# Attention steps: moving the next step's transposes between the two halves of the output projection, with unused semaphores removed

A Trainium2 kernel in raw Bass, reviewed for correctness before it was run.

## The reference

~~~python
import numpy as np
import jax
import jax.numpy as jnp
def _softmax(x, axis=-1):
    return jax.nn.softmax(x, axis=axis)
def _gelu(x):
    return jax.nn.gelu(x, approximate=True)
def _silu(x):
    return jax.nn.silu(x)
def _sigmoid(x):
    return jax.nn.sigmoid(x)
def _layernorm(x, axis=-1, eps=1e-05):
    m = jnp.mean(x, axis=axis, keepdims=True)
    v = jnp.var(x, axis=axis, keepdims=True)
    return (x - m) / jnp.sqrt(v + eps)
def _scatter_add(tgt, idx, src, axis=0):
    return tgt.at[idx].add(src)
def _segment_sum(src, seg, n):
    return jax.ops.segment_sum(src, seg, n)
kernel_name = 'mk_lm_tower_d2_tok_ids1024_r4_fd500e'
def setup_inputs(seed: int=0):
    np.random.seed(seed)
    _w = jnp.asarray
    def _rec_inputs():
        import jax
        import jax.numpy as jnp
        _rk = jax.random.key(seed)
        x = jax.random.randint(jax.random.fold_in(_rk, 1), (4, 512), 0, 31993, jnp.int32)
        return x
    x = _rec_inputs()
    def _L0_tok_setup():
        import jax, jax.numpy as jnp
        import numpy as np
        V, D, CTX, NL = (8000, 256, 512, 2)
        B, T = (4, 512)
        EPS = 1e-05
        def _layer_norm(x, gamma, beta):
            mu = jnp.mean(x, axis=-1, keepdims=True)
            var = jnp.var(x, axis=-1, keepdims=True)
            return gamma * (x - mu) / jnp.sqrt(var + EPS) + beta
        key = jax.random.key(seed)
        ks = jax.random.split(key, 12)
        s = 0.02
        return {'x': jax.random.randint(ks[0], (B, T), 0, V), 'emb': jax.random.normal(ks[1], (V, D), jnp.float32) * s, 'pos': jax.random.normal(ks[2], (CTX, D), jnp.float32) * s, 'wq': jax.random.normal(ks[3], (NL, D, D), jnp.float32) * s, 'wk': jax.random.normal(ks[4], (NL, D, D), jnp.float32) * s, 'wv': jax.random.normal(ks[5], (NL, D, D), jnp.float32) * s, 'wo': jax.random.normal(ks[6], (NL, D, D), jnp.float32) * s, 'wup': jax.random.normal(ks[7], (NL, D, 4 * D), jnp.float32) * s, 'bup': jnp.zeros((NL, 4 * D), jnp.float32), 'wdown': jax.random.normal(ks[8], (NL, 4 * D, D), jnp.float32) * s, 'bdown': jnp.zeros((NL, D), jnp.float32), 'ga': jnp.ones((NL, D), jnp.float32), 'ba': jnp.zeros((NL, D), jnp.float32), 'gm': jnp.ones((NL, D), jnp.float32), 'bm': jnp.zeros((NL, D), jnp.float32)}
    _L0_tok_all = _L0_tok_setup()
    _L0_tok_in = {k: v for k, v in _L0_tok_all.items() if k in ('emb', 'pos', 'wq', 'wk', 'wv', 'wo', 'wup', 'bup', 'wdown', 'bdown', 'ga', 'ba', 'gm', 'bm')}
    del _L0_tok_all
    def _L0_attn_setup():
        import jax, jax.numpy as jnp
        import numpy as np
        B, T, C = (4, 512, 256)
        NUM_HEADS = 16
        OUT_DIM = 256
        HEAD_DIM = OUT_DIM // NUM_HEADS
        key = jax.random.key(seed)
        kx, kk, kq, kv, kp = jax.random.split(key, 5)
        return {'x': jax.random.normal(kx, (B, T, C), dtype=jnp.float32), 'W_key': jax.random.normal(kk, (OUT_DIM, C), dtype=jnp.float32), 'W_query': jax.random.normal(kq, (OUT_DIM, C), dtype=jnp.float32), 'W_value': jax.random.normal(kv, (OUT_DIM, C), dtype=jnp.float32), 'W_proj': jax.random.normal(kp, (OUT_DIM, OUT_DIM), dtype=jnp.float32)}
    _L0_attn_all = _L0_attn_setup()
    _L0_attn_in = {k: v for k, v in _L0_attn_all.items() if k in ('W_key', 'W_query', 'W_value', 'W_proj')}
    del _L0_attn_all
    def _L0_ffn_setup():
        import jax, jax.numpy as jnp
        import numpy as np
        B, S, D, E = (2, 512, 256, 8)
        key = jax.random.key(seed)
        ks = jax.random.split(key, 5)
        x = jax.random.normal(ks[0], (B, S, D), dtype=jnp.float32)
        router_w = jax.random.normal(ks[1], (E, D), dtype=jnp.float32) * 0.02
        router_b = jnp.zeros((E,), dtype=jnp.float32)
        expert_w = jax.random.normal(ks[2], (E, D, D), dtype=jnp.float32) * 0.02
        expert_b = jnp.zeros((E, D), dtype=jnp.float32)
        return {'x': x, 'router_w': router_w, 'router_b': router_b, 'expert_w': expert_w, 'expert_b': expert_b}
    _L0_ffn_all = _L0_ffn_setup()
    _L0_ffn_in = {k: v for k, v in _L0_ffn_all.items() if k in ('router_w', 'router_b', 'expert_w', 'expert_b')}
    del _L0_ffn_all
    def _L1_attn_setup():
        import math
        import jax, jax.numpy as jnp
        import numpy as np
        EMB = 256
        HEADS = 16
        HEAD_DIM = EMB // HEADS
        def _srms_norm(x, eps=1e-12):
            dtype = x.dtype
            xf = x.astype(jnp.float32)
            scale = 1.0 / math.sqrt(x.shape[-1])
            n = jnp.linalg.norm(xf * scale, axis=-1, keepdims=True)
            return (xf / jnp.maximum(n, eps)).astype(dtype)
        key = jax.random.key(seed)
        ks = jax.random.split(key, 6)
        b, l = (4, 1024)
        x = jax.random.normal(ks[0], (b, l, EMB), dtype=jnp.float32)
        std = math.sqrt(2.0 / (EMB + EMB))
        Wq = jax.random.normal(ks[1], (EMB, EMB), dtype=jnp.float32) * std
        Wk = jax.random.normal(ks[2], (EMB, EMB), dtype=jnp.float32) * std
        Wv = jax.random.normal(ks[3], (EMB, EMB), dtype=jnp.float32) * std
        Wu = jax.random.normal(ks[4], (EMB, EMB), dtype=jnp.float32) * std
        Wo = jax.random.normal(ks[5], (EMB, EMB), dtype=jnp.float32) * std
        return {'x': x, 'Wq': Wq, 'Wk': Wk, 'Wv': Wv, 'Wu': Wu, 'Wo': Wo}
    _L1_attn_all = _L1_attn_setup()
    _L1_attn_in = {k: v for k, v in _L1_attn_all.items() if k in ('Wq', 'Wk', 'Wv', 'Wu', 'Wo')}
    del _L1_attn_all
    def _L1_ffn_setup():
        import jax, jax.numpy as jnp
        import numpy as np
        D_MODEL = 256
        D_FF = 512
        NUM_EXPERTS = 16
        TOP_K = 2
        CAPACITY_FACTOR = 1.25
        BATCH, SEQ = (4, 512)
        key = jax.random.key(seed)
        k0, k1, k2, k3 = jax.random.split(key, 4)
        x = jax.random.normal(k0, (BATCH, SEQ, D_MODEL), jnp.float32)
        gate_w = jax.random.normal(k1, (NUM_EXPERTS, D_MODEL), jnp.float32) / np.float32(np.sqrt(D_MODEL))
        w1 = jax.random.normal(k2, (NUM_EXPERTS, D_MODEL, D_FF), jnp.float32) / np.float32(np.sqrt(D_MODEL))
        w2 = jax.random.normal(k3, (NUM_EXPERTS, D_FF, D_MODEL), jnp.float32) / np.float32(np.sqrt(D_FF))
        return {'x': x, 'gate_w': gate_w, 'w1': w1, 'w2': w2}
    _L1_ffn_all = _L1_ffn_setup()
    _L1_ffn_in = {k: v for k, v in _L1_ffn_all.items() if k in ('gate_w', 'w1', 'w2')}
    del _L1_ffn_all
    return {'x': x, 'L0_tok_emb': _L0_tok_in['emb'], 'L0_tok_pos': _L0_tok_in['pos'], 'L0_tok_wq': _L0_tok_in['wq'], 'L0_tok_wk': _L0_tok_in['wk'], 'L0_tok_wv': _L0_tok_in['wv'], 'L0_tok_wo': _L0_tok_in['wo'], 'L0_tok_wup': _L0_tok_in['wup'], 'L0_tok_bup': _L0_tok_in['bup'], 'L0_tok_wdown': _L0_tok_in['wdown'], 'L0_tok_bdown': _L0_tok_in['bdown'], 'L0_tok_ga': _L0_tok_in['ga'], 'L0_tok_ba': _L0_tok_in['ba'], 'L0_tok_gm': _L0_tok_in['gm'], 'L0_tok_bm': _L0_tok_in['bm'], 'L0_attn_W_key': _L0_attn_in['W_key'], 'L0_attn_W_query': _L0_attn_in['W_query'], 'L0_attn_W_value': _L0_attn_in['W_value'], 'L0_attn_W_proj': _L0_attn_in['W_proj'], 'L0_ffn_router_w': _L0_ffn_in['router_w'], 'L0_ffn_router_b': _L0_ffn_in['router_b'], 'L0_ffn_expert_w': _L0_ffn_in['expert_w'], 'L0_ffn_expert_b': _L0_ffn_in['expert_b'], 'L1_attn_Wq': _L1_attn_in['Wq'], 'L1_attn_Wk': _L1_attn_in['Wk'], 'L1_attn_Wv': _L1_attn_in['Wv'], 'L1_attn_Wu': _L1_attn_in['Wu'], 'L1_attn_Wo': _L1_attn_in['Wo'], 'L1_ffn_gate_w': _L1_ffn_in['gate_w'], 'L1_ffn_w1': _L1_ffn_in['w1'], 'L1_ffn_w2': _L1_ffn_in['w2']}
def reference(x, L0_tok_emb, L0_tok_pos, L0_tok_wq, L0_tok_wk, L0_tok_wv, L0_tok_wo, L0_tok_wup, L0_tok_bup, L0_tok_wdown, L0_tok_bdown, L0_tok_ga, L0_tok_ba, L0_tok_gm, L0_tok_bm, L0_attn_W_key, L0_attn_W_query, L0_attn_W_value, L0_attn_W_proj, L0_ffn_router_w, L0_ffn_router_b, L0_ffn_expert_w, L0_ffn_expert_b, L1_attn_Wq, L1_attn_Wk, L1_attn_Wv, L1_attn_Wu, L1_attn_Wo, L1_ffn_gate_w, L1_ffn_w1, L1_ffn_w2):
    import jax
    import jax.numpy as jnp
    def _L0_tok_ref(x, emb, pos, wq, wk, wv, wo, wup, bup, wdown, bdown, ga, ba, gm, bm):
        import jax, jax.numpy as jnp
        import numpy as np
        V, D, CTX, NL = (8000, 256, 512, 2)
        B, T = (4, 512)
        EPS = 1e-05
        def _layer_norm(x, gamma, beta):
            mu = jnp.mean(x, axis=-1, keepdims=True)
            var = jnp.var(x, axis=-1, keepdims=True)
            return gamma * (x - mu) / jnp.sqrt(var + EPS) + beta
        Bx, Tx = x.shape
        d_model = emb.shape[-1]
        inv_sqrt_d = 1.0 / jnp.sqrt(jnp.asarray(d_model, jnp.float32))
        h = emb[x] + pos[:Tx][None, :, :]
        causal = jnp.tril(jnp.ones((Tx, Tx), bool))
        neg_inf = jnp.asarray(-jnp.inf, h.dtype)
        n_layers = wq.shape[0]
        for l in range(n_layers):
            residual = h
            q = h @ wq[l]
            k = h @ wk[l]
            v = h @ wv[l]
            wei = jnp.einsum('btd,bsd->bts', q, k) * inv_sqrt_d
            wei = jnp.where(causal[None], wei, neg_inf)
            attn = jax.nn.softmax(wei, axis=-1)
            out = jnp.einsum('bts,bsd->btd', attn, v)
            z = out @ wo[l]
            h = _layer_norm(residual + z, ga[l], ba[l])
            m = jax.nn.relu(h @ wup[l] + bup[l]) @ wdown[l] + bdown[l]
            h = _layer_norm(h + m, gm[l], bm[l])
        return h
    def _L0_attn_ref(x, W_key, W_query, W_value, W_proj):
        import jax, jax.numpy as jnp
        import numpy as np
        B, T, C = (4, 512, 256)
        NUM_HEADS = 16
        OUT_DIM = 256
        HEAD_DIM = OUT_DIM // NUM_HEADS
        b, t, c = x.shape
        h, hd = (NUM_HEADS, HEAD_DIM)
        inv_sqrt_c = c ** (-0.5)
        def proj(W):
            return jnp.einsum('btc,oc->bto', x, W).reshape(b, t, h, hd).transpose(0, 2, 1, 3) * inv_sqrt_c
        k = proj(W_key)
        q = proj(W_query)
        v = proj(W_value)
        scores = jnp.einsum('bhqd,bhkd->bhqk', q, k) * hd ** (-0.5)
        causal = jnp.tril(jnp.ones((t, t), dtype=bool))
        scores = jnp.where(causal, scores, -jnp.inf)
        weight = jax.nn.softmax(scores, axis=-1)
        out = jnp.einsum('bhqk,bhkd->bhqd', weight, v)
        out = out.transpose(0, 2, 1, 3).reshape(b, t, h * hd)
        out = jnp.einsum('bto,po->btp', out, W_proj) * W_proj.shape[-1] ** (-0.5)
        return out
    def _L0_ffn_ref(x, router_w, router_b, expert_w, expert_b):
        import jax, jax.numpy as jnp
        import numpy as np
        B, S, D, E = (2, 512, 256, 8)
        logits = jnp.einsum('bsd,ed->bse', x, router_w) + router_b
        probs = jax.nn.softmax(logits, axis=-1)
        weights = jnp.max(probs, axis=-1)
        top1 = jnp.argmax(probs, axis=-1)
        y_all = jnp.einsum('bsd,eod->bseo', x, expert_w) + expert_b
        y = jnp.take_along_axis(y_all, top1[:, :, None, None], axis=2)[:, :, 0, :]
        out = y * weights[:, :, None]
        return out
    def _L1_attn_ref(x, Wq, Wk, Wv, Wu, Wo):
        import math
        import jax, jax.numpy as jnp
        import numpy as np
        EMB = 256
        HEADS = 16
        HEAD_DIM = EMB // HEADS
        def _srms_norm(x, eps=1e-12):
            dtype = x.dtype
            xf = x.astype(jnp.float32)
            scale = 1.0 / math.sqrt(x.shape[-1])
            n = jnp.linalg.norm(xf * scale, axis=-1, keepdims=True)
            return (xf / jnp.maximum(n, eps)).astype(dtype)
        b, l, d = x.shape
        h, hd = (HEADS, HEAD_DIM)
        scale = math.sqrt(hd)
        def proj(W):
            return jnp.einsum('bld,ed->ble', x, W).reshape(b, l, h, hd).transpose(0, 2, 1, 3)
        q = jax.nn.relu(proj(Wq)) / scale
        k = jax.nn.relu(proj(Wk)) / scale
        v = proj(Wv)
        u = jax.nn.silu(proj(Wu))
        kv = jnp.einsum('bhlk,bhlv->bhkv', k, v)
        out = jnp.einsum('bhlk,bhkv->bhlv', q, kv)
        out = _srms_norm(out) * u
        out = out.transpose(0, 2, 1, 3).reshape(b, l, d)
        return jnp.einsum('bld,ed->ble', out, Wo)
    def _L1_ffn_ref(x, gate_w, w1, w2):
        import jax, jax.numpy as jnp
        import numpy as np
        D_MODEL = 256
        D_FF = 512
        NUM_EXPERTS = 16
        TOP_K = 2
        CAPACITY_FACTOR = 1.25
        BATCH, SEQ = (4, 512)
        B, S, d = x.shape
        T = B * S
        E, K = (NUM_EXPERTS, TOP_K)
        capacity = int(CAPACITY_FACTOR * T * K / E)
        xf = x.reshape(T, d)
        logits = xf @ gate_w.T
        probs = jax.nn.sigmoid(logits)
        top_vals, sel = jax.lax.top_k(probs, K)
        weights = top_vals / (top_vals.sum(-1, keepdims=True) + 1e-06)
        flat_sel = sel.reshape(-1)
        onehot = jax.nn.one_hot(flat_sel, E, dtype=jnp.int32)
        ranks = jnp.take_along_axis(jnp.cumsum(onehot, axis=0), flat_sel[:, None], axis=1)[:, 0] - 1
        valid = ranks < capacity
        sentinel = E * capacity
        slot = jnp.where(valid, flat_sel * capacity + ranks, sentinel)
        x_rep = jnp.repeat(xf, K, axis=0)
        padded = jnp.zeros((sentinel + 1, d), xf.dtype).at[slot].set(x_rep)
        padded = padded[:sentinel].reshape(E, capacity, d)
        h = jax.nn.gelu(jnp.einsum('ecd,edf->ecf', padded, w1), approximate=False)
        out_padded = jnp.einsum('ecf,efd->ecd', h, w2).reshape(sentinel, d)
        gathered = out_padded[jnp.minimum(slot, sentinel - 1)]
        gathered = jnp.where(valid[:, None], gathered, jnp.zeros((), xf.dtype))
        out = (gathered * weights.reshape(-1)[:, None]).reshape(T, K, d).sum(axis=1)
        return out.reshape(B, S, d)
    h = _L0_tok_ref(x, L0_tok_emb, L0_tok_pos, L0_tok_wq, L0_tok_wk, L0_tok_wv, L0_tok_wo, L0_tok_wup, L0_tok_bup, L0_tok_wdown, L0_tok_bdown, L0_tok_ga, L0_tok_ba, L0_tok_gm, L0_tok_bm)
    h = h + _L0_attn_ref(_layernorm(h, axis=-1), L0_attn_W_key, L0_attn_W_query, L0_attn_W_value, L0_attn_W_proj)
    h = h + _L0_ffn_ref(_layernorm(h, axis=-1), L0_ffn_router_w, L0_ffn_router_b, L0_ffn_expert_w, L0_ffn_expert_b)
    h = h + _L1_attn_ref(_layernorm(h, axis=-1), L1_attn_Wq, L1_attn_Wk, L1_attn_Wv, L1_attn_Wu, L1_attn_Wo)
    h = h + _L1_ffn_ref(_layernorm(h, axis=-1), L1_ffn_gate_w, L1_ffn_w1, L1_ffn_w2)
    return h
_drawn_inputs = setup_inputs
def setup_inputs(seed=0):
    import zlib
    import numpy as np
    out = dict(_drawn_inputs(seed))
    spreads = {'L0_tok_bup': (0.0, 0.1),
     'L0_tok_bdown': (0.0, 0.1),
     'L0_tok_ga': (1.0, 0.2),
     'L0_tok_ba': (0.0, 0.1),
     'L0_tok_gm': (1.0, 0.2),
     'L0_tok_bm': (0.0, 0.1),
     'L0_ffn_router_b': (0.0, 0.1),
     'L0_ffn_expert_b': (0.0, 0.1)}
    factors = {'L0_tok_wq': 3.809, 'L0_tok_wk': 3.368}
    for name, (base, spread) in spreads.items():
        noise = np.random.default_rng([zlib.crc32(name.encode()), seed]).standard_normal(out[name].shape)
        drawn = base * np.exp(spread * noise) if base else spread * noise
        out[name] = jnp.asarray(drawn.astype(out[name].dtype))
    for name, factor in factors.items():
        out[name] = (out[name] * factor).astype(out[name].dtype)
    return out
~~~

## The kernel before

This version passed the check below.

Parts that the change does not touch are left out, as marked.

~~~python
from contextlib import ExitStack
import concourse.bass as bass
from concourse import mybir
F32 = mybir.dt.float32
FR = mybir.dt.float32r
BF16 = mybir.dt.bfloat16
I32 = mybir.dt.int32
U32 = mybir.dt.uint32
ALU = mybir.AluOpType
ACT = mybir.ActivationFunctionType
AX = mybir.AxisListType
P = 128
B, T, D = 4, 512, 256
TT = T // P
NT = B * TT
KD = D // P
VOCAB = 8000
LAYERS = 2
FF = 4 * D
KF = FF // P
HEADS, HD = 16, 16
E8 = 8
E16, TOPK, DFF = 16, 2, 512
KE = DFF // P
CAP = int(1.25 * B * T * TOPK / E16)
SLOTS = E16 * CAP
CAP_TILES = [(0, 128), (128, 128), (256, CAP - 256)]
ZEROINGS = SLOTS // 256
LAST = CAP - 256
EPS = 1e-5
MH_SCALE = -(D ** -1.0) * HD ** -0.5
FAR = 1e30
STAGES = ["attn", "mlp", "attn", "mlp", "heads", "top1", "linear", "route"]
SEQ = [(s, b) for s in range(6) for b in range(B)] + [(6, 0), (6, 1), (7, 0), (6, 2), (7, 1), (6, 3), (7, 2), (7, 3)]
STEPS = len(SEQ)
LAST_LINEAR = SEQ.index((6, B - 1))
ITEMS = {"attn": TT, "heads": HEADS * TT}
BESIDE = [u for u in range(STEPS - 1) if SEQ[u][0] == 7]
def norm_order():
    out = list(range(STEPS))
    for u in BESIDE[:-1]:
        out[u], out[u + 1] = out[u + 1], out[u]
    return out
NORM_ORDER = norm_order()
def linear_next(u):
    return u + 2 < STEPS and SEQ[u + 2][0] == 6
def stage_of(u):
    return STAGES[SEQ[u][0]]
def batch_of(u):
    return SEQ[u][1]
def layer_of(u):
    return SEQ[u][0] // 2
def last_step(u):
    return SEQ.index((SEQ[u][0] - 1, batch_of(u)))
def same_next(u):
    return u + 1 < STEPS and stage_of(u + 1) == stage_of(u)
def same_last(u):
    return u > 0 and stage_of(u - 1) == stage_of(u)
def prep_keys(u):
    if u >= STEPS:
        return []
    s = stage_of(u)
    keys = ["T0", "T1"]
    if s == "attn":
        keys += ["q0", "q1", "k0", "k1", "v0", "v1"]
    if s == "heads":
        keys += [f"{n}{c}" for n in "qk" for c in range(HEADS // 4)] + ["v0", "v1"]
    if s == "linear":
        keys += ["q0", "q1"] + [f"kv{t}" for t in range(TT)] + ["g0", "g1"]
    return [(u, k) for k in keys]
def beside_keys(u):
    turned, nxt = prep_keys(u + 1), prep_keys(u + 2) if linear_next(u) else []
    return nxt[:5] + turned + nxt[5:6] + [(u + 1, "gate")] + nxt[6:]
def step_keys(u):
    s = stage_of(u)
    own = lambda *names: [(u, n) for n in names]
    nxt = prep_keys(u + 1)
    if s == "attn":
        return nxt[:2] + own("z0", "z1") + nxt[2:]
    if s == "heads":
        end = lambda x: [(x, n) for n in ("r1", "z0", "z1")]
        return (end(u - 1) if same_last(u) else []) + nxt[:6] + own("r0") + nxt[6:] + ([] if same_next(u) else end(u))
    if s == "mlp":
        return own(*[f"up{m}" for m in range(KF)]) + own("z0") + nxt[:2] + own("z1") + nxt[2:]
    if s == "top1":
        return own("gate") + nxt + own("mT", "b0", "b1")
    if s == "linear" and u + 1 not in BESIDE:
        return own("kvm", "o0", "o1") + nxt + own("T2", "T3", "z0", "z1")
    if s == "linear":
        late = [] if linear_next(u) else prep_keys(u + 2)
        return own("kvm", "o0", "o1") + beside_keys(u) + own("T2", "T3", "z0", "z1") + [(u + 1, "rank")] + late
    return [] if u in BESIDE else own("gate", "rank")
def ring_plan():
    plan, used, bank = {}, [0, 0], 1
    for u in range(-1, STEPS):
        for key in prep_keys(0) if u < 0 else step_keys(u):
            bank = 0 if u >= 0 and stage_of(u) == "heads" else 1 - bank
            plan[key] = (len(plan), bank, used[bank])
            used[bank] += 1
    return plan, used
RING, RING_USES = ring_plan()
BANK1_USES = next(before for order, bank, before in sorted(RING.values()) if bank and order > RING[(4 * B, "r0")][0])
def first_item(u):
    return sum(ITEMS.get(stage_of(x), 0) for x in range(u))
def groups_of(u):
    if stage_of(u) == "attn":
# ... lines 107 to 118 left out
Y_FIRST = 5
YS = TT * E8 // 2
def weight_chunks():
    out = []
    qkv = lambda name, l, w, last: [(name, l, kk, w, "proj", kk * w, last) for kk in range(KD)]
    for l in range(LAYERS):
        out += qkv("attn_qkv", l, 3 * D, (l * B + B - 5, "v1") if l == 0 else (B - 1, "v1"))
        last = (2 * B - 1, "up7"), (2 * B - 1, "z1")
        out += [("wup", l, kk, FF, "wide", kk * FF, last[0]) for kk in range(KD)]
        out += [("wdown", l, i, 4 * D, "wide", KD * FF + i * 4 * D, last[1]) for i in range(2)]
    out += qkv("heads_qk", None, 4 * D, (3 * B - 1, "v1"))
    out += [("heads_v", None, 0, KD * D, "values", 0, (3 * B - 1, "z1"))]
    out += [("top1_t", None, i, 4 * D, "wide", i * 4 * D, (4 * B - 1, "z1")) for i in range(4)]
    out += qkv("lin_qkvu", None, 4 * D, (5 * B - 1, "v1"))
    return out
CHUNKS = weight_chunks()
SPLIT_AFTER = {"vector": {-1: [0, 1], 0: [2, 3], 1: [4, 5]},
               "gpsimd": {4: [6, 7], 8: [8, 9], 9: [10, 11], 12: [12, 13, 14], 18: [15, 16], 19: [17, 18], 20: [19, 20]}}
BASE = 16512
LATE = 15
SPLIT_BY = {("attn", 0): 2, ("up", 0): 4, ("down", 0): 6, ("attn", 1): 8, ("up", 1): 10, ("down", 1): 12,
            "heads": 15, "top1": 19, "linear": 21}
PAIRS = HEADS * TT // 2
NORM_AT = 8
AHEAD = 3
def in_body(u):
    if stage_of(u - 1) == "attn" and same_last(u - 1) or stage_of(u - 1) == "mlp":
        return True
    return stage_of(u - 2) == "heads" or u == 4 * B + 1 or stage_of(u - 2) == stage_of(u) == "top1"
def opening(u):
    return [] if same_last(u) else range(2 * AHEAD)
def ahead_of(u, k):
    i = 2 * (k + AHEAD)
    if i < 2 * PAIRS:
        return [(u, i), (u, i + 1)]
    return [(u + 1, i - 2 * PAIRS), (u + 1, i - 2 * PAIRS + 1)] if same_next(u) else []
def tower_kernel(nc, a):
    ctx = ExitStack()
    with ctx:
# ... lines 158 to 167 left out
        def sem(name):
            return ctx.enter_context(nc.semaphore(name))
# ... lines 170 to 257 left out
        cnt = sb("cnt", [P, NT, E16], BF16)
        total = sb("total", [P, B, E16], BF16)
        wk = sb("wk", [P, TOPK, NT])
        slot_s = sb("slot_s", [P, TOPK, NT], U32)
        slot_g = idf[:, :, :].bitcast(U32)
        assert at[0] <= nc.sbuf_usable_end, at[0]
        ring = [ctx.enter_context(nc.psum_tensor(f"ring{i}", [P, T], F32)) for i in range(2)]
        s_bank = [ctx.enter_context(nc.psum_tensor(f"s_bank{i}", [P, T], F32)) for i in range(3)] + [ring[1]]
        pt_bank = [ctx.enter_context(nc.psum_tensor(f"pt_bank{i}", [P, T], F32)) for i in range(2)]
        o_bank = ctx.enter_context(nc.psum_tensor("o_bank", [P, T], F32))
        o_pair = [o_bank, s_bank[2]]
        up_bank = [s_bank[0], s_bank[1], s_bank[2], o_bank]
        y_bank = s_bank[0:3] + pt_bank + [o_bank]
        slots_x = nc.dram_tensor("slots_x", (SLOTS, D), F32, kind="Internal").ap()
        slots_y = nc.dram_tensor("slots_y", (SLOTS, D), F32, kind="Internal").ap()
        ids_in, pos_in, id_ready, const_p, const_v = sem("ids_in"), sem("pos_in"), sem("id_ready"), sem("const_p"), sem("const_v")
        emb_in = [sem(f"emb_in{b}") for b in range(B)]
        w_in = {n: sem(f"w_{n}") for n in ("out", "rows", "upb", "gates")}
        raw_in = [sem("raw_in0"), sem("raw_in1")]
        w_hi, w_split = sem("w_hi"), sem("w_split")
        gates_split = sem("gates_split")
        mh_part = sem("mh_part")
        xT_hi = sem("xT_hi")
        hid_hi, hid_split = sem("hid_hi"), sem("hid_split")
        zeroed = sem("zeroed")
        stats_ready, sd_ready, dve_step, norm_mid = sem("stats_ready"), sem("sd_ready"), sem("dve_step"), sem("norm_mid")
        xn_dve, xn_pool = sem("xn_dve"), sem("xn_pool")
        xn_turned = sem("xn_turned")
        pool_step = sem("pool_step")
        ring_full = sem("ring_full")
        ring_drained = [sem("ring_drained0"), sem("ring_drained1")]
        xT_read = sem("xT_read")
        qk_read = sem("qk_read")
        s_full, masked, exped, inverted, widened = sem("s_full"), sem("masked"), sem("exped"), sem("inverted"), sem("widened")
        pt_full = sem("pt_full")
        pt_drained = [sem("pt_drained0"), sem("pt_drained1")]
        av_done, o_full, o_drained, z_done = sem("av_done"), sem("o_full"), sem("o_drained"), sem("z_done")
        resid = sem("resid")
        odd_cleared = sem("odd_cleared")
        y_full, y_taken = sem("y_full"), sem("y_taken")
        gates, gexp, gmask = sem("gates"), sem("gexp"), sem("gmask")
        lin_step, lin_sd, lin_out, lin_act = sem("lin_step"), sem("lin_sd"), sem("lin_out"), sem("lin_act")
        counts, totals = sem("counts"), sem("totals")
        slots_set, kept = sem("slots_set"), sem("kept")
        scattered = sem("scattered")
        w1_in, w2_in, xe_in, ye_out = ([sem(f"w1_in{i}") for i in range(2)], [sem(f"w2_in{i}") for i in range(2)],
                                       [sem(f"xe_in{i}") for i in range(2)], [sem(f"ye_out{i}") for i in range(2)])
        e_turned, e_xhi, e_xT, e_up, e_gelu, e_hhi, e_hT, e_down, e_y = (sem(n) for n in (
            "e_turned", "e_xhi", "e_xT", "e_up", "e_gelu", "e_hhi", "e_hT", "e_down", "e_y"))
        w1_hi, w1_split, w2_hi, w2_split = sem("w1_hi"), sem("w1_split"), sem("w2_hi"), sem("w2_split")
        got_in = [sem(f"got_in{i}") for i in range(NT // 2)]
        mixed, mixed0, out_sent = sem("mixed"), sem("mixed0"), sem("out_sent")
        block = ctx.enter_context(nc.Block())
        def ring_free(eng, key):
            _, bank, before_it = RING[key]
            if before_it:
                eng.wait_ge(ring_drained[bank], before_it)
            return ring[bank]
        def filled(eng, key):
            eng.wait_ge(ring_full, RING[key][0] + 1)
        def ring_ready(eng, key):
            filled(eng, key)
            return ring[RING[key][1]]
        def ring_empty(key):
            return ring_drained[RING[key][1]]
        def drained(eng, key):
            eng.wait_ge(ring_drained[RING[key][1]], RING[key][2] + 1)
        def item_slot(u, i):
            return prob[:, (first_item(u) + i) % 8, :]
# ... lines 327 to 359 left out
        def _(sync):
# ... lines 361 to 386 left out
            for i, w in enumerate((a["L0_tok_wo"][0], a["L0_tok_wo"][1], a["heads_proj"], a["lin_o_t"])):
                sync.dma_start(out_w[:, i, :, :], w.rearrange("(k p) n -> p k n", p=P)).then_inc(w_in["out"], 16)
            for m in range(LAYERS):
                for i, n in enumerate(("bdown", "ga", "ba", "gm", "bm")):
                    sync.dma_start(rows[:, m, i, :], a[f"L0_tok_{n}"][m:m + 1, :].to_broadcast([P, D]))\
                        .then_inc(w_in["rows"], 16)
            sync.dma_start(up_b[:, :, :], a["bup_cols"]).then_inc(w_in["upb"], 16)
            sync.dma_start(gates_raw[:, :, :], a["gates_t"].rearrange("(k p) n -> p k n", p=P)).then_inc(w_in["gates"], 16)
            sync.dma_start(gate8_b[:, :], a["router_b"].to_broadcast([P, E8])).then_inc(w_in["gates"], 16)
            sync.dma_start(expert_b[:, :], a["L0_ffn_expert_b"]).then_inc(w_in["gates"], 16)
            for c in range(2, 6):
                load_chunk(c)
# ... lines 399 to 460 left out
        def _(pool):
# ... lines 462 to 493 left out
            def affine(u):
                p = u % 2
                l, r = ((u // B - 1) // 2, 1 if u // B % 2 == 1 else 3)
                if u == B:
                    pool.wait_ge(w_in["rows"], 160)
                pool.wait_ge(norm_mid, u - B + 1)
                row = lambda i: rows[:, l, i:i + 1, :].to_broadcast([P, TT, D])
                step(pool.tensor_tensor(out=xn[:, p, :, :], in0=xn[:, p, :, :], in1=row(r), op=ALU.mult))
                settle()
                pool.tensor_tensor(out=xn[:, p, :, :], in0=xn[:, p, :, :], in1=row(r + 1), op=ALU.add).then_inc(xn_pool, 1)
            for u in range(STEPS):
                if stage_of(u) == "heads":
# ... lines 506 to 509 left out
                if u == 3 * B + 1:
                    pool.wait_ge(av_done, first_group(4 * B))
                    pool.wait_ge(w_split, LATE)
                    pool.memset(v[:, :, :, :], 0.0).then_inc(odd_cleared, 1)
# ... lines 514 to 517 left out
                if stage_of(u) == "route":
                    b = batch_of(u)
                    filled(pool, (5 * B - 1, "z1"))
                    for x in [u] if u < STEPS - 2 else [u, u + 1] if u == STEPS - 2 else []:
                        pool.wait_ge(xn_dve, xn_count(x))
                        y = batch_of(x)
                        pool.tensor_copy(xf[:, y * TT:(y + 1) * TT, :], xn[:, x % 2, :, :]).then_inc(kept, 1)
                    pool.wait_ge(kept, b + 1)
                    if b == 0:
# ... lines 527 to 559 left out
        def _(pe):
# ... lines 561 to 566 left out
            def split_chain(out, pairs):
# ... lines 568 to 570 left out
                return ins
            def project(u, key):
                p, s, l = u % 2, stage_of(u), layer_of(u)
                k = key[1]
# ... lines 575 to 614 left out
            def prep(u):
                for key in prep_keys(u):
                    project(u, key)
            def scores(u, i):
                _, g, e, qt, j = items_of(u)[i]
# ... lines 620 to 641 left out
            def weigh(u, i, o_use):
# ... lines 643 to 648 left out
                if stage_of(u) == "attn" and o_use > 1:
                    pe.wait_ge(o_drained, o_use - 1)
                elif stage_of(u) == "heads" and qt == 0 and e == 0:
                    pe.wait_ge(o_drained, o_use)
                if stage_of(u) == "attn":
                    for c in range(KD):
                        for kt in range(qt + 1):
                            ins = mm(o_pair[qt % 2][:, c * P:(c + 1) * P], v[:, p, kt, c * P:(c + 1) * P],
                                     probT[:, m % 2, 0, kt * P:(kt + 1) * P], kt == 0, kt == qt)
                else:
                    vals = vodd if e else v
                    for kt in range(qt + 1):
                        for j in range(4):
                            c0 = g * P + 32 * j
                            ins = mm(o_bank[32 * j:32 * j + 32, qt * P:(qt + 1) * P], vals[:, p, kt, c0:c0 + 32],
                                     probT[:, m % 2, j, kt * P:(kt + 1) * P], e == 0 and kt == 0, e == 1 and kt == qt,
                                     tile_position=(0, 32 * j))
                ins.then_inc(av_done, 1)
            def widths(u, g):
                bank = ring_free(pe, (u, f"r{g}"))
                pe.wait_ge(widened, KD * batch_of(u) + g + 1)
                for qt in range(TT):
                    ins = pe.transpose(bank[:, qt * P:(qt + 1) * P], hinv_wide[:, g, qt * P:(qt + 1) * P], ident[:, :])
                ins.then_inc(ring_full, 1)
            def out_half(u, w, x):
                bank = ring_free(pe, (u, f"z{x}"))
                for t in range(2):
                    tt = 2 * x + t
                    ins = chain(bank[:, t * D:(t + 1) * D], [(oT[:, c, tt * P:(tt + 1) * P], w[:, c, :]) for c in range(KD)])
                ins.then_inc(ring_full, 1)
            def oT_stands(u):
                drained(pe, (u, "r0"))
                drained(pe, (u, "r1"))
            def out_proj(u, w):
                if u == 0:
                    pe.wait_ge(w_in["out"], 64)
                for x in range(2):
                    out_half(u, w, x)
            def linear_products(u):
                p = u % 2
                for k in ("q0", "q1", "kv0", "kv1", "kv2", "kv3", "g0", "g1"):
                    drained(pe, (u, k))
                bank = ring_free(pe, (u, "kvm"))
                for c in range(KD):
                    ins = chain(bank[:, c * P:(c + 1) * P],
                                [(lin_k[:, p, t, c * P:(c + 1) * P], v[:, p, t, c * P:(c + 1) * P]) for t in range(TT)])
                ins.then_inc(ring_full, 1)
                drained(pe, (u, "kvm"))
                for x in range(2):
                    bank = ring_free(pe, (u, f"o{x}"))
                    for t in range(2):
                        tt = 2 * x + t
                        for c in range(KD):
                            ins = mm(bank[:, t * D + c * P:t * D + (c + 1) * P], qk[:, 0, p, c, tt * P:(tt + 1) * P],
                                     kvm[:, p, c, :], True, True)
                    ins.then_inc(ring_full, 1)
            def linear_out(u):
                for c in range(KD):
                    bank = ring_free(pe, (u, f"T{2 + c}"))
                    pe.wait_ge(lin_out, batch_of(u) + 1)
                    for t in range(TT):
                        ins = pe.transpose(bank[:, t * P:(t + 1) * P], lin_y[:, u % 2, t, c * P:(c + 1) * P], ident[:, :])
                    ins.then_inc(ring_full, 1)
                drained(pe, (u, "T2"))
                drained(pe, (u, "T3"))
                out_proj(u, out_w[:, 3])
            def route_gate(u):
                drained(pe, (u, "T0"))
# ... lines 717 to 728 left out
                    pe.wait_ge(totals, b)
                for t in range(TT):
                    tt = b * TT + t
                    ins = chain(bank[:, t * E16:(t + 1) * E16],
                                [(before[:, :], cnt[:, tt, :])] + [(ones_b[:, :], cnt[:, y, :]) for y in range(b * TT, tt)]
                                + ([(ones_b[:, :], total[:, b, :])] if b else []))
                ins.then_inc(ring_full, 1)
            o_uses = 0
            pe.wait_ge(const_p, 2)
            prep(0)
            for u in range(STEPS):
                s, p, l = stage_of(u), u % 2, layer_of(u)
                n0, m0 = first_item(u), first_group(u)
                if s == "attn":
                    if not same_last(u):
                        for key in prep_keys(u)[2:]:
                            drained(pe, key)
                        for i in range(TT):
                            scores(u, i)
                    else:
                        drained(pe, (u, "v0"))
                        drained(pe, (u, "v1"))
                    for i in range(TT):
                        turn(u, i)
                        if i:
                            weigh(u, i - 1, o_uses)
                            o_uses += 1
                    for key in prep_keys(u + 1)[:2]:
                        project(u + 1, key)
                    weigh(u, TT - 1, o_uses)
                    o_uses += 1
                    pe.wait_ge(o_drained, o_uses)
                    out_proj(u, out_w[:, l])
                    for key in prep_keys(u + 1)[2:]:
                        if key[1] == "v1":
                            for k in ("q0", "q1", "k0", "k1"):
                                drained(pe, (u + 1, k))
                            for i in range(TT):
                                scores(u + 1, i)
                        project(u + 1, key)
                elif s == "heads":
                    if not same_last(u):
                        for key in prep_keys(u)[2:]:
                            drained(pe, key)
                    else:
                        drained(pe, (u, "v0"))
                        drained(pe, (u, "v1"))
                    nxt = prep_keys(u + 1)
                    if not same_last(u):
                        pe.wait_ge(o_drained, o_uses)
                    for i in opening(u):
                        scores(u, i)
                    for k in range(PAIRS):
                        for x, i in ahead_of(u, k):
                            if x > u and i == 0:
                                for key in prep_keys(x)[2:-2]:
                                    drained(pe, key)
                            scores(x, i)
                        turn(u, 2 * k)
                        turn(u, 2 * k + 1)
# ... lines 789 to 792 left out
                        if same_last(u):
# ... lines 794 to 800 left out
                            if k in (4, 6):
                                out_half(u - 1, out_w[:, 2], k // 2 - 2)
                        if k >= 7 and k % 2 == 1 and nxt:
                            project(u + 1, nxt.pop(0))
                        if k == 18:
                            widths(u, 0)
                    if not same_next(u):
                        weigh(u, PAIRS // 2 - 1, o_uses)
                        o_uses += 1
                        widths(u, 1)
                        oT_stands(u)
                        pe.wait_ge(masked, n0 + 2 * PAIRS)
                        out_proj(u, out_w[:, 2])
                elif s == "mlp":
                    drained(pe, (u, "T0"))
# ... lines 816 to 825 left out
                    for x in range(2):
# ... lines 827 to 835 left out
                        ins.then_inc(ring_full, 1)
                        for key in prep_keys(u + 1)[2:] if x else prep_keys(u + 1)[:2]:
                            project(u + 1, key)
                elif s == "top1":
                    drained(pe, (u, "T0"))
                    drained(pe, (u, "T1"))
                    if batch_of(u) == 0:
                        pe.wait_ge(w_in["gates"], 48)
                        pe.wait_ge(gates_split, 2)
                    bank = ring_free(pe, (u, "gate"))
# ... lines 846 to 850 left out
                    if not same_last(u):
                        pe.wait_ge(masked, n0)
                        for x in range(2):
                            pe.wait_ge(pt_drained[x], n0 // 2)
                        pe.wait_ge(o_drained, o_uses)
                    def expert_pair(i):
                        t, e, n = i // (E8 // 2), i % (E8 // 2), YS * batch_of(u) + i
# ... lines 858 to 949 left out
        def _(act):
# ... lines 951 to 953 left out
            def root(u, w):
                n = first_norm(u) + w
                act.wait_ge(stats_ready, n + 1)
                act.activation(sd[:, n % 2, :], mv[:, n % 2, :, 1], ACT.Sqrt, bias=eps_c[:, 0:1]).then_inc(sd_ready, 1)
            def take(u, key):
                p, s, k = u % 2, stage_of(u), key[1]
                if k[0] == "T":
# ... lines 961 to 1000 left out
            def copy_item(u, i):
# ... lines 1002 to 1006 left out
                if mm >= 2:
                    act.wait_ge(av_done, mm - 1)
                act.activation(probT[:, mm % 2, j, 0:(qt + 1) * P], pt_bank[n % 2][:, 0:(qt + 1) * P], ACT.Copy)\
                    .then_inc(pt_drained[n % 2], 1)
            def o_take(u, g):
                act.wait_ge(av_done, first_group(u) + 8 * g + 8)
                filled(act, (last_out(u), "z1"))
                act.activation(oT[:, g, :], o_bank[:, :], ACT.Copy).then_inc(o_drained, 1)
            def choice_exp(u):
                act.wait_ge(gates, B + batch_of(u) + 1)
# ... lines 1017 to 1020 left out
            for u in range(STEPS):
# ... lines 1022 to 1058 left out
                elif s == "mlp":
                    if u == B:
                        act.wait_ge(w_in["upb"], 16)
                    for m in range(KF):
                        key = (u, f"up{m}")
                        n = hidden_before(u) + m
                        if m == 0:
                            act.wait_ge(av_done, first_group(u))
                        if n >= 4:
                            act.wait_ge(hid_split, n - 3)
# ... lines 1069 to 1082 left out
                elif s == "linear":
# ... lines 1084 to 1091 left out
                    for key in prep_keys(u + 1)[:4] if not beside else (beside_keys(u) if linear_next(u) else prep_keys(u + 1))[:4]:
                        take(key[0], key)
                    act.wait_ge(lin_step, batch_of(u) + 1)
                    act.activation(srms[:, 1, :, :], srms[:, 0, :, :], ACT.Sqrt, scale=1.0 / HD).then_inc(lin_sd, 1)
                    if not beside:
                        for key in prep_keys(u + 1)[4:]:
                            take(u + 1, key)
                    elif linear_next(u):
                        for key in beside_keys(u)[4:]:
                            if key[1] == "g0":
                                act.wait_ge(lin_out, batch_of(u) + 1)
                            if key[1] != "gate":
                                take(key[0], key)
# ... lines 1105 to 1157 left out
        def _(dve):
# ... lines 1159 to 1238 left out
            def front(u):
                if u >= STEPS:
                    return
                if u < B:
# ... lines 1243 to 1245 left out
                    if u == 0:
                        dve.wait_ge(pos_in, 16)
                    dve.tensor_tensor(out=xn[:, p, :, :], in0=h[:, b * TT:(b + 1) * TT, :], in1=pos, op=ALU.add).then_inc(xn_dve, 1)
                    return
                for n in range(4 * norms_of(u) - 2):
                    norm_part(u, n)
            def take(u, key):
                p, s, k = u % 2, stage_of(u), key[1]
                if k[0] == "T":
# ... lines 1255 to 1303 left out
            def copy_item(u, i):
# ... lines 1305 to 1307 left out
                if mm >= 2:
                    dve.wait_ge(av_done, mm - 1)
                dve.tensor_copy(probT[:, mm % 2, j, 0:(qt + 1) * P], pt_bank[n % 2][:, 0:(qt + 1) * P]).then_inc(pt_drained[n % 2], 1)
            def residual(u, base, parts=(0, 1)):
                b, p = batch_of(u), u % 2
                for x in parts:
# ... lines 1314 to 1316 left out
                    if stage_of(u) == "attn":
                        step(dve.scalar_tensor_tensor(out=h[:, r.start, :], in0=bank[:, 0:D], scalar=rinv[:, p, 2 * x:2 * x + 1],
                                                      in1=xn[:, p, 2 * x, :], op0=ALU.mult, op1=ALU.add))
                        dve.scalar_tensor_tensor(out=h[:, r.start + 1, :], in0=bank[:, D:2 * D],
                                                 scalar=rinv[:, p, 2 * x + 1:2 * x + 2], in1=xn[:, p, 2 * x + 1, :],
                                                 op0=ALU.mult, op1=ALU.add).then_inc(ring_empty(key), 1)
                        continue
                    src = xn[:, p, 2 * x:2 * x + 2, :] if base == "xn" else h[:, r, :]
                    dve.tensor_tensor(out=h[:, r, :], in0=bank[:, :].rearrange("p (t d) -> p t d", t=2), in1=src, op=ALU.add)\
                        .then_inc(ring_empty(key), 1)
                    if stage_of(u) == "mlp":
                        if u == B:
                            dve.wait_ge(w_in["rows"], 160)
                        drained(dve, key)
                        step(dve.tensor_tensor(out=h[:, r, :], in0=h[:, r, :],
                                               in1=rows[:, layer_of(u), 0:1, :].to_broadcast([P, 2, D]), op=ALU.add))
            def first_of(dst, vals, top, width):
                t1 = ga_[:, 4, :, 0:width]
# ... lines 1335 to 1341 left out
                step(dve.tensor_reduce(m, t1, AX.X, ALU.max))
                settle()
                step(dve.tensor_tensor(out=dst, in0=t1, in1=wide(m), op=ALU.is_equal))
                settle()
            def o_take(u, qt):
                dve.wait_ge(av_done, first_group(u) + qt + 1)
                dve.tensor_copy(oT[:, :, qt * P:(qt + 1) * P],
                                o_pair[qt % 2][:, 0:D].rearrange("p (c q) -> p c q", c=KD))\
                    .then_inc(o_drained, 1)
            def attention(u):
                if not same_last(u):
                    for i in range(TT):
                        mask_item(u, i)
                dve.wait_ge(exped, first_item(u) + TT)
                step(dve.reciprocal(rinv[:, u % 2, :], rsum[:, u % 2, :]))
                copy_item(u, 1)
                if same_last(u) and norms_of(u + 1):
                    norm_part(u + 1, 0)
                o_take(u, 0)
                if same_last(u):
                    if norms_of(u + 1):
                        norm_part(u + 1, 1)
                    else:
                        front(u + 1)
                o_take(u, 1)
                copy_item(u, 3)
                o_take(u, 2)
                for key in prep_keys(u + 1)[:2]:
                    take(u + 1, key)
                o_take(u, 3)
                settle()
                residual(u, "xn")
                for key in prep_keys(u + 1)[2:]:
                    if key[1] == "v1":
                        for i in range(TT):
                            mask_item(u + 1, i)
                    take(u + 1, key)
            def divide(u, g):
                key = (u, f"r{g}")
                bank = ring_ready(dve, key)
                dve.wait_ge(o_drained, LAYERS * B * TT + KD * batch_of(u) + g + 1)
                dve.tensor_tensor(out=oT[:, g, :], in0=bank[:, :], in1=oT[:, g, :], op=ALU.mult)\
                    .then_inc(ring_empty(key), 1)
            def many_heads(u):
                nxt = prep_keys(u + 1)
                for i in opening(u):
                    mask_item(u, i)
                for k in range(PAIRS):
                    for x, i in ahead_of(u, k):
                        mask_item(x, i)
                    copy_item(u, 2 * k + 1)
                    if same_last(u):
                        if k == 3:
                            divide(u - 1, 1)
                        if k in (5, 7):
                            residual(u - 1, "h", [k // 2 - 2])
                    if k == 19:
                        divide(u, 0)
                    if k >= 7 and k % 2 == 1 and nxt:
                        take(u + 1, nxt.pop(0))
                    if not same_last(u) and k < 6:
                        norm_part(u + 1, k)
                    if k >= NORM_AT and k % 2 == NORM_AT % 2 and (k - NORM_AT) // 2 < 4 * norms_of(u + 2) - 2:
                        norm_part(u + 2, (k - NORM_AT) // 2)
                    if k in (14, 30):
                        g = k // 16
                        dve.wait_ge(exped, first_item(u) + 32 * g + 32)
                        if batch_of(u) or g:
                            dve.wait_ge(widened, KD * batch_of(u) + g)
                        dve.reciprocal(hinv[:, g, :], hsum[:, g, :]).then_inc(inverted, 1)
                if not same_next(u):
                    divide(u, 1)
                    residual(u, "h")
            def feed_forward(u):
                n = hidden_before(u)
# ... lines 1417 to 1434 left out
                if u == 4 * B - 2:
                    norm_part(u + 2, 2)
                    norm_part(u + 2, 3)
                residual(u, "xn", [0])
                for key in prep_keys(u + 1)[:2]:
                    take(u + 1, key)
                residual(u, "xn", [1])
                for key in prep_keys(u + 1)[2:]:
                    take(u + 1, key)
            def wide(y, n):
                return y.unsqueeze(2).to_broadcast([P, TT, n])
            def top1(u):
                b, p = batch_of(u), u % 2
                if b == 0:
                    dve.wait_ge(w_in["gates"], 48)
                key = (u, "gate")
                bank = ring_ready(dve, key)
# ... lines 1452 to 1487 left out
            def linear(u):
# ... lines 1489 to 1509 left out
                settle()
                dve.tensor_reduce(srms[:, 0, :, :], heads(sq), AX.X, ALU.add).then_inc(lin_step, 1)
                if beside:
                    prep(u + 1)
                step(dve.tensor_tensor(out=gated, in0=o, in1=gate_u[:, p, :, :], op=ALU.mult))
                dve.wait_ge(lin_sd, b + 1)
                step(dve.tensor_scalar(srms[:, 2, :, :], srms[:, 1, :, :], 1e-12, None, ALU.max))
                settle()
                step(dve.reciprocal(srms[:, 0, :, :], srms[:, 2, :, :]))
                settle()
                dve.tensor_tensor(out=heads(lin_y[:, p, :, :]), in0=heads(gated),
                                  in1=srms[:, 0, :, :].unsqueeze(3).to_broadcast([P, TT, HEADS, HD]), op=ALU.mult)\
                    .then_inc(lin_out, 1)
                if not beside:
                    residual(u, "h")
# ... lines 1525 to 1620 left out
            for u in range(STEPS):
# ... lines 1622 to 1625 left out
                if u == 1:
                    dve.wait_ge(w_in["gates"], 48)
                    dve.tensor_copy(gates_hl[:, 0, :, :], gates_raw[:, :, :]).then_inc(gates_split, 1)
                    dve.wait_ge(gates_split, 1)
# ... lines 1630 to 1687 left out
def kernel(**inputs):
# ... lines 1689 to 1712 left out
    for name, array in arrays.items():
        sent[f"in_{name}"] = np.ascontiguousarray(array)
        a[name] = nc.dram_tensor(f"in_{name}", array.shape, mybir.dt.from_np(array.dtype), kind="ExternalInput").ap()
    a["out"] = nc.dram_tensor("out_0_dram", (B, T, D), F32, kind="ExternalOutput").ap()
# ... lines 1717 to 1720 left out
~~~

## The change

In the second attention layer, and in the last step of the first, the transposes T0 and T1 of the next step's normed input move from before the last weighting matmul to between the two output-projection halves. This gives the normalisation more time and fills PE while the first half is drained. The ring plan, the PE program and the DVE program all take the new order from one predicate, `late_turn`. The wait for the output weights moves to the place where they are first read, and semaphores no longer needed are dropped.

~~~diff
--- before.py
+++ after.py
@@ -55,8 +55,10 @@
 def same_next(u):
     return u + 1 < STEPS and stage_of(u + 1) == stage_of(u)
 def same_last(u):
     return u > 0 and stage_of(u - 1) == stage_of(u)
+def late_turn(u):
+    return layer_of(u) > 0 or not same_next(u)
 def prep_keys(u):
     if u >= STEPS:
         return []
     s = stage_of(u)
@@ -75,9 +77,9 @@
     s = stage_of(u)
     own = lambda *names: [(u, n) for n in names]
     nxt = prep_keys(u + 1)
     if s == "attn":
-        return nxt[:2] + own("z0", "z1") + nxt[2:]
+        return (own("z0") + nxt[:2] + own("z1") if late_turn(u) else nxt[:2] + own("z0", "z1")) + nxt[2:]
     if s == "heads":
         end = lambda x: [(x, n) for n in ("r1", "z0", "z1")]
         return (end(u - 1) if same_last(u) else []) + nxt[:6] + own("r0") + nxt[6:] + ([] if same_next(u) else end(u))
     if s == "mlp":
@@ -281,23 +283,19 @@
         hid_hi, hid_split = sem("hid_hi"), sem("hid_split")
         zeroed = sem("zeroed")
         stats_ready, sd_ready, dve_step, norm_mid = sem("stats_ready"), sem("sd_ready"), sem("dve_step"), sem("norm_mid")
         xn_dve, xn_pool = sem("xn_dve"), sem("xn_pool")
-        xn_turned = sem("xn_turned")
         pool_step = sem("pool_step")
         ring_full = sem("ring_full")
         ring_drained = [sem("ring_drained0"), sem("ring_drained1")]
-        xT_read = sem("xT_read")
-        qk_read = sem("qk_read")
         s_full, masked, exped, inverted, widened = sem("s_full"), sem("masked"), sem("exped"), sem("inverted"), sem("widened")
         pt_full = sem("pt_full")
         pt_drained = [sem("pt_drained0"), sem("pt_drained1")]
-        av_done, o_full, o_drained, z_done = sem("av_done"), sem("o_full"), sem("o_drained"), sem("z_done")
-        resid = sem("resid")
+        av_done, o_drained = sem("av_done"), sem("o_drained")
         odd_cleared = sem("odd_cleared")
         y_full, y_taken = sem("y_full"), sem("y_taken")
         gates, gexp, gmask = sem("gates"), sem("gexp"), sem("gmask")
-        lin_step, lin_sd, lin_out, lin_act = sem("lin_step"), sem("lin_sd"), sem("lin_out"), sem("lin_act")
+        lin_step, lin_sd, lin_out = sem("lin_step"), sem("lin_sd"), sem("lin_out")
         counts, totals = sem("counts"), sem("totals")
         slots_set, kept = sem("slots_set"), sem("kept")
         scattered = sem("scattered")
         w1_in, w2_in, xe_in, ye_out = ([sem(f"w1_in{i}") for i in range(2)], [sem(f"w2_in{i}") for i in range(2)],
@@ -679,10 +677,8 @@
             def oT_stands(u):
                 drained(pe, (u, "r0"))
                 drained(pe, (u, "r1"))
             def out_proj(u, w):
-                if u == 0:
-                    pe.wait_ge(w_in["out"], 64)
                 for x in range(2):
                     out_half(u, w, x)
             def linear_products(u):
                 p = u % 2
@@ -752,14 +748,20 @@
                         turn(u, i)
                         if i:
                             weigh(u, i - 1, o_uses)
                             o_uses += 1
-                    for key in prep_keys(u + 1)[:2]:
+                    turned_keys = prep_keys(u + 1)[:2]
+                    for key in [] if late_turn(u) else turned_keys:
                         project(u + 1, key)
                     weigh(u, TT - 1, o_uses)
                     o_uses += 1
                     pe.wait_ge(o_drained, o_uses)
-                    out_proj(u, out_w[:, l])
+                    if u == 0:
+                        pe.wait_ge(w_in["out"], 64)
+                    out_half(u, out_w[:, l], 0)
+                    for key in turned_keys if late_turn(u) else []:
+                        project(u + 1, key)
+                    out_half(u, out_w[:, l], 1)
                     for key in prep_keys(u + 1)[2:]:
                         if key[1] == "v1":
                             for k in ("q0", "q1", "k0", "k1"):
                                 drained(pe, (u + 1, k))
@@ -1365,13 +1367,17 @@
                         front(u + 1)
                 o_take(u, 1)
                 copy_item(u, 3)
                 o_take(u, 2)
-                for key in prep_keys(u + 1)[:2]:
+                turned_keys = prep_keys(u + 1)[:2]
+                for key in [] if late_turn(u) else turned_keys:
                     take(u + 1, key)
                 o_take(u, 3)
                 settle()
-                residual(u, "xn")
+                residual(u, "xn", [0])
+                for key in turned_keys if late_turn(u) else []:
+                    take(u + 1, key)
+                residual(u, "xn", [1])
                 for key in prep_keys(u + 1)[2:]:
                     if key[1] == "v1":
                         for i in range(TT):
                             mask_item(u + 1, i)
~~~

## The check

The check is the build for the chip, then a run in the instruction-level simulator with its race detector on. The run must end, and the outputs must be finite and agree with the reference within bounds. The ways it can end:

A. it passes
B. a data race: two accesses to the same memory (SBUF, PSUM or DRAM) that nothing orders, a PSUM bank conflict among them
C. a semaphore race: a wait that different increments can meet, or an increment or clear that is not ordered with a wait and can change what the wait sees
D. deadlock or hang: instructions wait on each other for ever, whether the build finds the cycle, the simulator stops, or the run times out
E. NaN or inf turns up in an output or on the way
F. wrong values: finite, but they differ from the reference by more than the check allows
G. a read of memory that was never written or still holds another tile's data, or an access out of bounds
H. the build refuses the kernel: no space, an operand or instruction that the hardware rules do not allow, or a check of the builder such as low-precision accumulation
I. the chip stops the program with an error

## The review, before the run

**Ring order, the main risk.** `late_turn(u)` is consulted only in attention steps. SEQ puts attention at u = 0..3 (layer 0) and 8..11 (layer 1), so it holds for u = 3 and 8..11.
- The plan lists z0, T0, T1, z1, then the rest.
- PE issues `out_half(..., 0)`, the turned keys, `out_half(..., 1)`, then `prep_keys(u + 1)[2:]`.
- DVE does `residual(u, "xn", [0])`, the takes, `residual(u, "xn", [1])`, then the rest.

All three agree. For u = 0..2 all three keep T0, T1, z0, z1.

**Banks and counts.** Four keys still alternate over two banks. The old order was T0:a, T1:b, z0:a, z1:b. The new one is z0:a, T0:b, T1:a, z1:b. z1 keeps its order number, bank and use count, and so does every later key. `BANK1_USES`, the chunk wait on `(3 * B - 1, "z1")` and `filled(act, (last_out(u), "z1"))` are therefore unmoved. PE refills a bank only after its previous use is drained, so ACT and DVE increments on one `ring_drained` semaphore stay ordered. This also prevents the collision described in the Trainium skill's "PSUM — Partial Sum Buffer".

**xT complete before q0 reads it.** Previously z0 and z1 implied that T0 and T1 were drained. Now z1's `ring_free` waits for T0 and q0's waits for T1. For u = 3 and 11 the next step is mlp. It begins with `drained(pe, (u, "T0"))`, and up0 takes T1's bank, so it also waits for T1.

**Deadlock.**
- PE now runs weigh(3) before T0. It needs DVE's `copy_item(u, 3)` and `o_drained` at 4u+2 (counting layer-0 steps from zero), which `o_take(u, 1)` gives.
- `pe.wait_ge(o_drained, o_uses)` needs `o_take(u, 3)`. DVE now reaches that without passing a T take.
- z0 needs only oT and `out_w`. Its drain needs only z0 full.
- ACT may sit at T0 meanwhile, but nothing PE or DVE does before T0 needs later ACT work. weigh(2) needs ACT's copy of item 2, and it already preceded T0 in the old order.
- T1 waits for z0's drain, which precedes DVE's T takes. z1 waits for T0's drain, which precedes `residual [1]`. No cycle appears.

**Buffers in flight.**
- xn: `residual [1]` reads `xn[:, u % 2]` later than before. The next writer is the norm of u+2, in step u+1 on DVE and then Pool behind `norm_mid`. `in_body` holds for u+2 = 5, 10, 11, 12 and 13. T reads the other parity.
- h: written per batch and read by the norm for the step four later. The mlp step already uses this same z0, T0, T1, z1 interleave.
- oT: the next `o_take` comes after DVE has waited for z1 full.
- rinv: written before `settle()` and two-deep by parity, so the same-engine read hazard in the Trainium skill's "VectorE: DVE Perf Modes" stays covered.
- xT: writes move later, behind the same earlier reads.

**Output weights.** `pe.wait_ge(w_in["out"], 64)` stands before the first `out_half` at u = 0. Four DMAs of 16 give 64. Heads and linear run later on the same PE queue.

**Scope and numerics.** `late_turn` is defined after `layer_of` and after `same_next`. `turned_keys` is local to each program. No arithmetic, shape or dtype changes.

**Least trusted place.** The seven removed semaphores (`xn_turned`, `xT_read`, `qk_read`, `o_full`, `z_done`, `resid`, `lin_act`) matter if a left-out line still names one, since the build would then stop with a NameError. The visible hand-offs use `ring_full`, `ring_drained`, `av_done`, `o_drained` and `lin_out` for the corresponding roles, so they look like leftovers. ACT's attention branch is also left out. It takes no z key in the visible scheme, and the relative order of its T keys is unchanged.

A 92%, B 2%, C 1%, D 2%, E 0.3%, F 1%, G 0.5%, H 1%, I 0.2%.

Forecast: A

## The result

The version passed the check.

## Which parts matter

Each of these was run through the same check:

- the change without its part at lines 79 to 285 (from `return nxt[:2] + own("z0", "z1") + nxt[2:]`) of the kernel before: deadlocked ("DeadlockException: Deadlock detected! / simulate(): machine quiescent with 29 timeline(s) still parked — deadlock: /   core 0 I-10715: parked on SemWait { wait: SyncWait { sync_type: semaphore, id: 131, ant_name: Some("ring_full"), wait_mode: sem_ge_imm, wait_value: Some(41), wait_reg: None }, receive_overhead_ns: 7 }")
- the change without its part at lines 289 to 295 (from `xT_read = sem("xT_read")`) of the kernel before: passed the check
- the change without its part at lines 299 to 684 (from `lin_step, lin_sd, lin_out, lin_act = sem("lin_step"), sem("lin_sd"), s`) of the kernel before: passed the check

## Why

**The ring plan must match the two programs, and a run proves it.** A consumer waits for a count, not for a named fill: `eng.wait_ge(ring_full, RING[key][0] + 1)`. A producer waits for the earlier use of its bank: `eng.wait_ge(ring_drained[bank], before_it)`. `step_keys` must therefore list the keys in the order in which PE issues them. The line `own("z0") + nxt[:2] + own("z1") if late_turn(u)` does that for steps 3 and 8 to 11.

The run without that line deadlocked on `ring_full` with `wait_value: Some(41)`, and the number can be counted out. The keys of `prep_keys(0)` take orders 0 to 7. Steps 0, 1 and 2 add ten each, 8 to 37. At step 3 the old plan gives T0 = 38, T1 = 39, z0 = 40 and z1 = 41, with even orders on bank 0. A wait for 41 is thus the wait for z0 of step 3.

In PE's code, `out_half(u, out_w[:, l], 0)` stands before `project(u + 1, key)`. Under the old plan z0 asks for 20 drains of bank 0. Nineteen uses (orders 0 to 36) come earlier, and the twentieth is T0, whose fill stands later on PE. PE stops at z0 with 38 fills made. In DVE's code, `residual(u, "xn", [0])` stands before the takes of T0 and T1, and it waits for 41 fills. PE waits for a drain of T0, which cannot happen before PE itself fills T0; DVE waits for PE. The message prints only the `ring_full` wait, so PE's place is reached by the count.

**With the matching plan the ring moves.** At step 3, z0 = 38 on bank 0, T0 = 39 on bank 1, T1 = 40 on bank 0 and z1 = 41 on bank 1. z0 needs the drain of order 36, `v0` of step 3, which PE had already waited for with `drained(pe, (u, "v0"))`. T0 needs order 37, `v1`, likewise drained. T1 needs z0's drain, which `residual [0]` gives before DVE's takes. z1 needs T0's drain. z1 keeps its order, bank and use count, so no later key shifts.

**The transposed input is complete before its readers.** T0 and T1 no longer both precede z0 and z1. z1 still waits for T0's bank, and the key after z1 takes T1's bank: `up0` after steps 3 and 11, `q0` after steps 8 to 10. PE passes both waits before it reads either half.

**The attention output.** `pe.wait_ge(o_drained, o_uses)` stands before the first half, and `o_take(u, 3)` stands before the late takes on DVE. Had DVE kept its takes ahead of `o_take(u, 3)`, it could wait for a fill that PE issues only after that drain. Whether it would stop depends on which engine drains each T key (not run).

**Output weights.** `pe.wait_ge(w_in["out"], 64)` now stands before the first `out_half` at step 0; four loads of 16 meet it. The run that kept the old wait in `out_proj` and the `lin_act` semaphore passed. After the change the printed calls of `out_proj` stand in heads and linear, and step 0's attention branch no longer calls it, so that old test for step 0 is never true.

**Removed semaphores.** The run that kept `xT_read`, `qk_read`, `o_full`, `z_done` and `resid` passed, and so did the full version. Their removal does not matter to the result. `xn_turned` went together with the ring plan and was not run alone.

**Not settled.** Neither the PE part nor the DVE part was undone alone. The safety of `xn` under the later `residual [1]` rests on the pass and on the alternation by `u % 2`. No run gives a time.

## On a chip

The pass leaves open how the new order of neighbouring Vector instructions behaves on silicon, where the Trainium skill's "VectorE: DVE Perf Modes" reports stale same-engine reads without a semaphore; the code keeps `settle()` before the residual. Whether the later transposes save any time on the chip rests on nothing shown.

## The review in hindsight

The forecast was right. The deciding step was comparing the three orders, "All three agree", and then the remark that "z1 keeps its order number, bank and use count, and so does every later key". The run without the plan line shows that this agreement is what holds the kernel up: it stopped at the z0 of step 3.

One step was thin. "z0 needs only oT and `out_w`" leaves out z0's own wait for its bank, and that is the wait on which PE sticks in the deadlocked run. The line to check was `ring_free` with the new plan: at step 3 z0 follows `v0` on bank 0, and `drained(pe, (u, "v0"))` has already passed. The conclusion stands.

The least trusted place was the dropped semaphores. Two runs that between them kept six of the seven passed, as the full version did without them, so that worry did not matter.

## What to carry to other kernels

When consumers wait for a count in a shared ring, a change of order must reach the plan, the producer and the consumers together; here new programs on the old plan deadlocked. Number the fills by hand up to the first step that changes, and check each producer's wait for its bank as well as each consumer's wait for its fill. Check too whether the first key after the moved ones, here z1, keeps its number, bank and use count; if it does not, the later waits shift as well.
